# A change to a kernel

A Trainium2 kernel in raw Bass. Each change is traced through the code before it is run; then its result is given, and at the end why.

## The inputs

The reference program's inputs, by name, type and shape:

~~~text
x: float32 [32, 128, 128]
ctx_768: float32 [32, 128, 96]
L0_xattn_ln1_g: float32 [128]
L0_xattn_ln1_b: float32 [128]
L0_xattn_Wq1: float32 [128, 1024]
L0_xattn_Wk1: float32 [128, 1024]
L0_xattn_Wv1: float32 [128, 1024]
L0_xattn_Wo1: float32 [1024, 128]
L0_xattn_bo1: float32 [128]
L0_xattn_ln2_g: float32 [128]
L0_xattn_ln2_b: float32 [128]
L0_xattn_Wq2: float32 [128, 1024]
L0_xattn_Wk2: float32 [96, 1024]
L0_xattn_Wv2: float32 [96, 1024]
L0_xattn_Wo2: float32 [1024, 128]
L0_xattn_bo2: float32 [128]
L0_xattn_ln3_g: float32 [128]
L0_xattn_ln3_b: float32 [128]
L0_xattn_Wp: float32 [128, 1024]
L0_xattn_bp: float32 [1024]
L0_xattn_Wf2: float32 [512, 128]
L0_xattn_bf2: float32 [128]
L1_xattn_Wq: float32 [128, 128]
L1_xattn_bq: float32 [128]
L1_xattn_Wk: float32 [96, 128]
L1_xattn_bk: float32 [128]
L1_xattn_Wv: float32 [96, 128]
L1_xattn_bv: float32 [128]
L1_xattn_Wo: float32 [128, 128]
L1_xattn_bo: float32 [128]
L1_xattn_ln_g: float32 [128]
L1_xattn_ln_b: float32 [128]
L1_xattn_W1: float32 [128, 512]
L1_xattn_b1: float32 [512]
L1_xattn_W2: float32 [512, 128]
L1_xattn_b2: float32 [128]
L2_xattn_Wq: float32 [128, 1024]
L2_xattn_Wk: float32 [96, 1024]
L2_xattn_Wv: float32 [96, 1024]
L2_xattn_Wo: float32 [1024, 128]
L2_xattn_bo: float32 [128]
L2_xattn_gamma: float32 [128]
L2_xattn_beta: float32 [128]
L3_xattn_Wq: float32 [128, 128]
L3_xattn_Wk: float32 [128, 96]
L3_xattn_Wv: float32 [128, 96]
L3_xattn_Wo: float32 [128, 128]
L3_xattn_bo: float32 [128]
~~~

## The kernel

This version passes the check below. Parts that the changes do not touch are left out, as marked.

~~~python
from contextlib import ExitStack
from dataclasses import dataclass
import concourse.bass as bass
from concourse import mybir
FP32 = mybir.dt.float32
ALU = mybir.AluOpType
ACT = mybir.ActivationFunctionType
AX = mybir.AxisListType
BATCHES, TOKENS, DIM = 32, 128, 128
CTX = 96
HEADS = 16
WIDE = 64
# ... lines 13 to 15 left out
FF_HIDDEN = 4 * DIM
BANK = 512
START_COUNT = 10
SLOT_HEADS = 8
# ... lines 20 to 36 left out
class At:
    def __init__(self, n, i=None):
        self.n, self.i = n, i
    def plus(self, k):
        return At(self.n + k, self.i)
    def times(self, per, k=0):
        if self.i is None:
            return per * self.n + k
        return self.i * per + (per * self.n + k)
    @property
    def index(self):
# ... lines 48 to 54 stand in the diff
        self.per_step = dict.fromkeys(seen, 0)
        for _, _, engine in order:
            self.per_step[engine] += 1
# ... lines 58 to 64 stand in the diff
                    self.at_fill.append((engine, seen[engine]))
    def count(self, name, at):
        base = self.nth[name, at.n]
        return base if at.i is None else at.i * self.per_step[self.engine[name]] + base
    def bank(self, name, at):
        return self.fill[name, at.n] % self.BANKS
    def before(self, name, at):
        n = self.fill[name, at.n] - self.BANKS
        if n < 0:
            return None
        engine, base = self.at_fill[n]
        return engine, (base if at.i is None else at.i * self.per_step[engine] + base)
def pipeline(engine, step, first, last, steady_first, steady_last, before_loop=lambda: None):
    count = (steady_last - steady_first + 1) // 2 * 2
    for t in range(first, steady_first):
        step(At(t))
    before_loop()
    with engine.Fori(0, count // 2) as turn:
        i = turn * 2
        step(At(steady_first, i))
        step(At(steady_first + 1, i))
    for t in range(steady_first + count, last + 1):
        step(At(t))
# ... lines 88 to 90 left out
def build(nc, a, out):
    ctx = ExitStack()
    with ctx:
        def sb(name, shape):
            return ctx.enter_context(nc.sbuf_tensor(name, shape, FP32))
        def sem(name):
            return ctx.enter_context(nc.semaphore(name))
        x = sb("x", [TOKENS, BATCHES, DIM])
        ctxT = sb("ctxT", [CTX + 1, BATCHES, TOKENS])
        ident = sb("ident", [128, 128])
        ones_row = CTX
        W = {}
# ... lines 103 to 105 left out
        for layer in ("L1", "L3"):
# ... lines 107 to 111 left out
        head_mask = sb("head_mask", [128, SLOT_HEADS])
        quad_mask = sb("quad_mask", [128, 4])
        wp = sb("wp", [DIM, 2 * FF_HIDDEN])
        wf2 = sb("wf2", [128, 4, DIM])
        w1 = sb("w1", [DIM, FF_HIDDEN])
        w2 = sb("w2", [128, 4, DIM])
        bp = sb("bp", [128, 8])
        b1 = sb("b1", [128, 4])
        norm = {n: (sb(f"{n}_g", [DIM, 1]), sb(f"{n}_b", [DIM, 1])) for n in ("ln1", "ln2", "ln3", "L1_ln", "L2_ln")}
# ... lines 121 to 126 stand in the diff
                W[layer, w] = first_layers.enter_context(nc.sbuf_tensor(f"{layer}_w{w}", shape, FP32))
        consts_ready = sem("consts_ready")
# ... lines 129 to 132 left out
        loaded = {g: sem(f"loaded_{g}") for g in groups}
        stored = sem("stored")
        loads = dict.fromkeys(loaded, 0)
        def load(queue, group, dst, src):
            loads[group] += 16
            queue.dma_start(dst, src).then_inc(loaded[group], 16)
# ... lines 139 to 167 left out
        def later_loads(sp, t):
# ... lines 169 to 209 left out
        def set_ones_row(pool, part):
            batches = slice(early * part, early * (part + 1))
            nc.gpsimd.memset(ctxT[ones_row:ones_row + 1, batches, :], 1.0).then_inc(ones_row_ready, 1)
            pool.wait_ge(ones_row_ready, part + 1)
        def set_masks(pool):
            nc.gpsimd.memset(head_mask[:, :], 1.0).then_inc(mask_ready, 1)
            steps = 1
# ... lines 217 to 227 left out
            pool.wait_ge(mask_ready, steps + 1)
        ALL = 16
        with nc.sbuf_tensor("ctx_rows", [TOKENS, BATCHES, CTX], FP32) as ctx_rows:
            with nc.allow_non_contiguous_dma(reason="a few hundred bias elements, once"):
                first = Layer("L0a", W["L0a", "q"], W["L0a", "k"], W["L0a", "v"], W["L0a", "o"], bias["L0a"],
                              scale=WIDE ** -0.5, kv_rows=DIM, norm=norm["ln1"], from_context=False,
                              norm_loaded=((loaded["ln1"], ALL * 2),),
# ... lines 235 to 237 left out
                second = Layer("L0b", W["L0b", "q"], W["L0b", "k"], W["L0b", "v"], W["L0b", "o"], bias["L0b"],
                               scale=WIDE ** -0.5, kv_rows=CTX, norm=norm["ln2"], norm_loaded=loaded_L0b,
                               qk_loaded=(loaded_L0b, ()), rest_loaded=loaded_L0b)
                setup = Setup(ctx_rows, ((loaded["ctx"], ALL),),
                              [(W["L3", w], W["L3", w + "T"], cols)
                               for w, cols in (("q", DIM), ("k", CTX), ("v", CTX), ("o", DIM))],
# ... lines 244 to 259 stand in the diff
        narrow = Layer("L3", W["L3", "qT"], W["L3", "kT"], W["L3", "vT"], W["L3", "oT"], bias["L3"],
                       scale=NARROW ** -0.5, kv_rows=CTX)
# ... lines 262 to 267 stand in the diff
    weights: list
# ... lines 269 to 275 stand in the diff
    SQUARES = TOKENS // SQUARE
    LANDED = 16 * SQUARES
    items = BATCHES * len(layers)
    first, last = -7, items
# ... lines 280 to 283 left out
    weights_step = items - 2
    by_pe = ((items - 2, 1), (items - 1, 0), (items - 1, 1))
    other_orders = {t: order[:8] + [(f"ctx{n}", 0, "act") for n in groups] + order[8:] for t, groups in turns.items()}
# ... lines 287 to 299 stand in the diff
        return at.n % BATCHES == 0 and at.i is None
    def batch(at):
        return at.times(1, -BATCHES * (at.n // BATCHES))
    with ExitStack() as ctx:
        def sb(tile, shape):
            return ctx.enter_context(nc.sbuf_tensor(f"{name}_{tile}", shape, FP32))
        def sem(signal):
            return ctx.enter_context(nc.semaphore(f"{name}_{signal}"))
        rows_h = sb("rows_h", [TOKENS, DIM])
        hT = sb("hT", [DIM, 2, 2, TOKENS])
# ... lines 310 to 318 left out
        stats = sb("stats", [TOKENS, 2, 6])
        wait_carrier = sb("wait_carrier", [TOKENS, 1])
        table_loader = sb("table_loader", [TOKENS, 1])
        moments = sb("moments", [TOKENS, 2, 2])
        var_eps = sb("var_eps", [TOKENS, 2, 1])
        rstd = sb("rstd", [TOKENS, 2, 1])
# ... lines 325 to 331 left out
        emptied = {"act": sem("ring_emptied_act"), "dve": sem("ring_emptied_dve")}
        stats_ready, moments_ready = sem("stats_ready"), sem("moments_ready")
        var_ready, rstd_ready = sem("var_ready"), sem("rstd_ready")
# ... lines 335 to 353 left out
        def bank(fill, at):
            return ring_banks[:, ring.bank(fill, at), :]
        def await_filled(engine, fill, at):
            engine.wait_ge(filled[ring.engine[fill]], ring.count(fill, at))
        def await_emptied(engine, fill, at):
            engine.wait_ge(emptied[ring.engine[fill]], ring.count(fill, at))
        def await_all(engine, ready):
            for semaphore, value in ready:
                engine.wait_ge(semaphore, value)
        def steps(engine, step, before_loop=lambda n: None):
# ... lines 364 to 417 left out
        def _(pe):
            keep_clock(nc, scores[:, 0, 0, 0, :], ident, START_COUNT)
            def start_fill(fill, at):
                before = ring.before(fill, at)
                if before:
                    pe.wait_ge(emptied[before[0]], before[1])
                return bank(fill, at)
            def filled_by(instruction, fill):
                instruction.then_inc(filled[ring.engine[fill]], 1)
# ... lines 427 to 500 left out
                filled_by(nc.tensor.transpose(start_fill("hT", at)[:, 0:TOKENS], rows_h[:, :], ident[:, :]), "hT")
# ... lines 502 to 510 left out
            def turn_context(at, n):
                if n == 0:
                    await_all(pe, setup.ctx_loaded)
# ... lines 514 to 518 left out
            def turn_weights(at):
                await_all(pe, setup.weights_loaded)
# ... lines 521 to 524 left out
            def step(t):
                if here(t, 2):
                    score(t.plus(2), 0)
                    score(t.plus(2), 1)
# ... lines 529 to 535 stand in the diff
                if here(t, 4):
                    queries_keys(t.plus(4), 0)
                    queries_keys(t.plus(4), 1)
                if t.i is None:
# ... lines 540 to 619 left out
        def _(dve):
# ... lines 621 to 651 left out
            def add_up(at):
                dve.wait_ge(exp_ready[1], at.times(1, 1))
                nc.vector.tensor_reduce(sums[:, :, 1, :], slot_probs(at, 1).rearrange("p (r i) k -> p r i k", r=2),
                                        AX.X, ALU.add).then_inc(sum_ready, 1)
# ... lines 656 to 663 left out
            def turn_squares(at, s):
# ... lines 665 to 667 left out
                nc.vector.transpose(squares[:, at.n % 2, :, SLOT_HEADS * s:SLOT_HEADS * (s + 1), :]
                                    .rearrange("p j h a -> p h j a"),
                                    slot_probs(at, s).rearrange("p h (j b) -> p h j b", b=SQUARE)
# ... lines 671 to 680 stand in the diff
                dve.wait_ge(x_bias_ready, at.times(1, 1))
                nc.vector.tensor_tensor(x[:, batch(at), :], bank("Wo", at)[:, 0:DIM], x_bias[:, at.n % 2, :],
                                        ALU.add).then_inc(emptied["dve"], 1)
            def turned_weights(at):
# ... lines 685 to 687 left out
                done.then_inc(emptied["dve"], 1)
            def turned_probs(at, n):
                await_filled(dve, f"T{n}", at)
                nc.vector.tensor_copy(turned_to(at, n), by_head(bank(f"T{n}", at))).then_inc(emptied["dve"], 1)
            def step(t):
                if here(t, 2):
# ... lines 694 to 700 stand in the diff
                if here(t, -1):
                    finish(t.plus(-1))
                if t.n == items - 3 and t.i is None:
# ... lines 704 to 707 left out
                if t.n == items - 1:
                    turned_probs(t, 2)
                if here(t, 1) and (t.i is not None or (t.n + 1, 1) not in by_pe):
# ... lines 711 to 719 stand in the diff
                    invert(t.plus(2), 1)
                if here(t, 2) and (t.i is not None or (t.n + 2, 0) not in by_pe):
                    turn_squares(t.plus(2), 0)
            def before_loop(n):
                if n == 0:
                    dve.wait_ge(*x_loaded["rest"])
            steps(dve, step, before_loop)
        @block.gpsimd
        def _(pool):
            def inverse_deviation(at):
                p = at.n % 2
                pool.wait_ge(moments_ready, at.times(1, 1))
                if at.n >= 2:
                    pool.wait_ge(rows_h_ready, at.times(1, -1))
                nc.gpsimd.tensor_tensor(var_eps[:, p, :], moments[:, p, 1:2], eps[:, :], ALU.add).then_inc(var_ready, 1)
# ... lines 735 to 744 left out
            def stage_context(at):
# ... lines 746 to 750 left out
                nc.gpsimd.tensor_copy(cT[:, at.n // 2 % 2, at.n % 2, :], ctxT[0:CTX, batch(at), :]).then_inc(cT_ready, 1)
            def divide(at, s):
                pool.wait_ge(inverted[s], at.times(1, 1))
                to = slot_probs(at, s).rearrange("p (r i) k -> p r i k", r=2)
                nc.gpsimd.tensor_tensor(to, to, inv_sum[:, :, s, :].unsqueeze(3)
                                        .to_broadcast([TOKENS, 2, GROUP, TOKENS]), ALU.mult).then_inc(divided, 1)
            def step(t):
                if here(t, 5) and layer_of(t.plus(5)).from_context:
                    stage_context(t.plus(5))
                if here(t, 1):
# ... lines 761 to 767 stand in the diff
                if t.i is None and t.n - min(turns) in range(4):
                    pool.wait_ge(divided, t.plus(2).times(2, 2))
                    setup.set_ones_row(pool, t.n - min(turns))
                if t.n == max(turns):
                    setup.set_masks(pool)
            def before_loop(n):
# ... lines 774 to 785 stand in the diff
    def here(at, lag):
        return 0 <= at.n + lag < BATCHES
    with ExitStack() as ctx:
        def sb(name, shape):
            return ctx.enter_context(nc.sbuf_tensor(f"{N.name}_{name}", shape, FP32))
        def sem(name):
            return ctx.enter_context(nc.semaphore(f"{N.name}_{name}"))
        rows_h = sb("rows_h", [TOKENS, DIM])
        hT = sb("hT", [DIM, 2, TOKENS])
# ... lines 795 to 801 left out
        oT = sb("oT", [128, TOKENS])
# ... lines 803 to 808 stand in the diff
        ring_banks = ctx.enter_context(nc.psum_tensor(f"{N.name}_ring", [128, Ring.BANKS, BANK], FP32))
        filled = {"act": sem("ring_filled_act"), "dve": sem("ring_filled_dve")}
        emptied = {"act": sem("ring_emptied_act"), "dve": sem("ring_emptied_dve")}
# ... lines 812 to 817 left out
        exp_ready = [sem("exp_ready_0"), sem("exp_ready_1")]
# ... lines 819 to 824 stand in the diff
        def await_filled(engine, name, at):
            engine.wait_ge(filled[ring.engine[name]], ring.count(name, at))
        def await_emptied(engine, name, at):
            engine.wait_ge(emptied[ring.engine[name]], ring.count(name, at))
        def steps(engine, step):
# ... lines 830 to 833 left out
        def _(pe):
            keep_clock(nc, scores[:, 0, 0, 0, :], ident, START_COUNT)
            for semaphore, value in waits:
                pe.wait_ge(semaphore, value)
            def start_fill(name, at):
                before = ring.before(name, at)
                if before:
                    pe.wait_ge(emptied[before[0]], before[1])
                return bank(name, at)
            def filled_by(instruction, name):
                instruction.then_inc(filled[ring.engine[name]], 1)
# ... lines 845 to 878 left out
            def weigh(name, at):
# ... lines 880 to 894 left out
                filled_by(last, name)
# ... lines 896 to 901 stand in the diff
                                           start=True, stop=True), "Wo")
            def step(t):
# ... lines 904 to 916 left out
                if here(t, 1):
# ... lines 918 to 923 stand in the diff
            steps(pe, step)
        @block.scalar
        def _(act):
            nc.scalar.activation(table_loader[:, :], ident[:, 0:1], ACT.Exp)
            def copied(to, src):
                nc.scalar.activation(to, src, ACT.Copy).then_inc(emptied["act"], 1)
# ... lines 930 to 941 left out
            def projections(at):
# ... lines 943 to 946 left out
                src = bank("qk", at)
# ... lines 948 to 964 left out
        def _(dve):
# ... lines 966 to 981 left out
            def subtract_maxima(at):
                nc.vector.tensor_tensor(probs[:, at.n % 2, 1, :, :],
                                        scores[:, 1, :, :, :].rearrange("p r i k -> p (r i) k"),
                                        row_max[:, 1, :].unsqueeze(2).to_broadcast([TOKENS, SLOT_HEADS, TOKENS]),
                                        ALU.subtract).then_inc(shifted, 1)
            def values(at):
                await_filled(dve, "v", at)
                nc.vector.tensor_copy(v[:, at.n % 2, :, :].rearrange("p g (j k) -> p g j k", k=SKEW)[:, :, :, 0:NARROW],
                                      bank("v", at)[:, 0:DIM].rearrange("p (g j d) -> p g j d", j=4, d=NARROW)
                                      ).then_inc(emptied["dve"], 1)
            def divide(at):
                await_filled(dve, "sum", at)
                nc.vector.reciprocal(invT[:, :], bank("sum", at)[:, 0:TOKENS]).then_inc(emptied["dve"], 1)
                await_emptied(dve, "sum", at)
                await_filled(dve, "PV", at)
                nc.vector.tensor_tensor(oT[:, :], bank("PV", at)[:, 0:TOKENS], invT[:, :],
                                        ALU.mult).then_inc(emptied["dve"], 1)
# ... lines 999 to 1004 stand in the diff
                                        ALU.add).then_inc(emptied["dve"], 1)
            def step(t):
                if here(t, 1):
                    row_maxima(t.plus(1), 0)
# ... lines 1009 to 1020 stand in the diff
        @block.gpsimd
        def _(pool):
            for semaphore, value in waits:
                pool.wait_ge(semaphore, value)
            def copy_rows(at):
                if at.n >= 1:
                    await_filled(pool, "hT", at.plus(-1))
                nc.gpsimd.tensor_copy(rows_h[:, :], x[:, at.index, :]).then_inc(rows_h_ready, 1)
            def stage_context(at):
                if at.n >= 2:
                    await_filled(pool, "v", at.plus(-2))
                nc.gpsimd.tensor_copy(cT[0:N.kv_rows, at.n % 2, :],
                                      ctxT[0:N.kv_rows, at.index, :]).then_inc(cT_ready, 1)
            def set_keys_apart(at):
                p = at.n % 2
                await_emptied(pool, "qk", at)
                nc.gpsimd.tensor_tensor(k_apart[:, p, :, :],
# ... lines 1038 to 1043 stand in the diff
                if here(t, 3) and not here(t, 1):
                    stage_context(t.plus(3))
                if here(t, 2):
# ... lines 1047 to 1052 stand in the diff
             ("n.T0", -3, "act"), ("n.T1", -3, "act"), ("w.Wo", -1, "dve"), ("n.T2", -3, "act"), ("n.T3", -3, "act"),
             ("n.iT", -3, "act"), ("w.q1", 2, "act"), ("n.hT", -1, "act"), ("w.k1", 2, "act"), ("n.PV", -3, "dve"),
             ("n.qk", -1, "act"), ("w.hT", 3, "dve"), ("w.v0", 1, "act"), ("n.Wo", -3, "dve"), ("w.v1", 1, "act"),
             ("n.v", -2, "act")]
    first, last = -4, BATCHES + 3
# ... lines 1058 to 1073 left out
    ring = Ring(order, range(first, last + 1), BATCHES,
# ... lines 1075 to 1080 left out
    def here(at, lag):
        return 0 <= at.n + lag < BATCHES
    with ExitStack() as ctx:
        def sb(name, shape):
            return ctx.enter_context(nc.sbuf_tensor(f"{W.name}{N.name}_{name}", shape, FP32))
        def sem(name):
            return ctx.enter_context(nc.semaphore(f"{W.name}{N.name}_{name}"))
# ... lines 1088 to 1098 left out
        stats = sb("stats", [TOKENS, 2, 6])
        wait_carrier = sb("wait_carrier", [TOKENS, 1])
        table_loader = sb("table_loader", [TOKENS, 1])
        moments = sb("moments", [TOKENS, 2, 2])
        var_eps = sb("var_eps", [TOKENS, 2, 1])
        rstd = sb("rstd", [TOKENS, 2, 1])
# ... lines 1105 to 1128 left out
        emptied = {"act": sem("ring_emptied_act"), "dve": sem("ring_emptied_dve")}
        stats_ready, moments_ready = sem("stats_ready"), sem("moments_ready")
        var_ready, rstd_ready = sem("var_ready"), sem("rstd_ready")
# ... lines 1132 to 1155 left out
        def bank(name, at):
            return ring_banks[:, ring.bank(name, at), :]
        def await_filled(engine, name, at):
            engine.wait_ge(filled[ring.engine[name]], ring.count(name, at))
# ... lines 1160 to 1181 left out
            def start_fill(name, at):
                before = ring.before(name, at)
                if before:
                    pe.wait_ge(emptied[before[0]], before[1])
                return bank(name, at)
            def filled_by(instruction, name):
                instruction.then_inc(filled[ring.engine[name]], 1)
# ... lines 1189 to 1839 left out
        def _(sp):
# ... lines 1841 to 1856 left out
            for t in range(first, last + 2):
# ... lines 1858 to 1863 left out
                if here(At(t), 1) and t + 1 != LAST_WIDE:
# ... lines 1865 to 1879 stand in the diff
        def sem(name):
            return ctx.enter_context(nc.semaphore(f"{layer}_{name}"))
        stats = sb("stats", [TOKENS, 2, SIZE, 6])
        wait_carrier = sb("wait_carrier", [TOKENS, 1])
        table_loader = sb("table_loader", [TOKENS, 1])
        moments = sb("moments", [TOKENS, 2, SIZE, 2])
# ... lines 1886 to 1892 stand in the diff
        gate_banks = ctx.enter_context(nc.psum_tensor(f"{layer}_gate", [128, GATE_BANKS, BANK], FP32))
        if gated:
            value_banks = ctx.enter_context(nc.psum_tensor(f"{layer}_value", [128, CHUNKS, BANK], FP32))
        out_bank = ctx.enter_context(nc.psum_tensor(f"{layer}_out", [128, BANK], FP32))
        turn_bank = ctx.enter_context(nc.psum_tensor(f"{layer}_turn", [128, BANK], FP32))
        stats_ready = sem("stats_ready")
        moments_ready = sem("moments_ready")
        var_ready = sem("var_ready")
        rstd_ready = sem("rstd_ready")
        rows_ready = sem("rows_ready")
        turned = sem("turned")
        hT_ready = sem("hT_ready")
# ... lines 1905 to 1911 left out
            base_sum = sem("base_sum")
# ... lines 1913 to 1919 stand in the diff
            return value_banks[:, c, 0:SIZE * TOKENS]
        @block.tensor
        def _(pe):
            keep_clock(nc, gate_banks[:, 0, 0:128], ident, START_COUNT)
# ... lines 1924 to 1938 stand in the diff
                            pe.wait_ge(gelu_ready, at.times(CHUNKS, c - 1))
                    elif at.n > 0:
                        pe.wait_ge(hidden_ready, at.times(CHUNKS, c - 3))
                    gate_col = FF_HIDDEN + 128 * c if gated else 128 * c
                    nc.tensor.matmul(gate_bank(c), w_in[:, gate_col:gate_col + 128], hT[:, at.n % 2, :],
                                     start=True, stop=True).then_inc(gate_full, 1)
                    if gated:
                        if at.n > 0:
                            pe.wait_ge(hidden_ready, at.times(CHUNKS, c - 3))
                        nc.tensor.matmul(value_bank(c), w_in[:, 128 * c:128 * c + 128],
                                         hT[:, at.n % 2, :], start=True, stop=True).then_inc(value_full, 1)
            def contract(at):
# ... lines 1951 to 1953 left out
                for k in range(SIZE):
                    for c in range(CHUNKS):
                        last = nc.tensor.matmul(out_bank[:, 128 * k:128 * (k + 1)],
                                                hidden[:, at.n % 2, c, 128 * k:128 * (k + 1)], w_out[:, c, :],
# ... lines 1958 to 1968 stand in the diff
            steps(pe, step)
        @block.scalar
        def _(act):
            nc.scalar.activation(table_loader[:, :], eps[:, :], ACT.Gelu)
            for semaphore, value in waits:
                act.wait_ge(semaphore, value)
            def activate(at):
                for c in range(CHUNKS):
                    act.wait_ge(gate_full, at.times(CHUNKS, c + 1))
                    if gated:
                        if at.n > 0:
                            act.wait_ge(hidden_ready, at.times(CHUNKS, c - 3))
                        nc.scalar.activation(gelu[:, c, :], gate_bank(c), ACT.Gelu,
                                             bias=b_in[:, CHUNKS + c:CHUNKS + c + 1]).then_inc(gelu_ready, 1)
                    else:
                        if at.n >= 2:
                            act.wait_ge(out_full, at.times(1, -1))
                        nc.scalar.activation(hidden[:, at.n % 2, c, :], gate_bank(c), ACT.Gelu,
                                             bias=b_in[:, c:c + 1]).then_inc(hidden_ready, 1)
# ... lines 1988 to 1990 left out
            steps(act, step)
        @block.vector
        def _(dve):
            for semaphore, value in waits:
# ... lines 1995 to 2019 stand in the diff
            def gate(at):
                for c in range(CHUNKS):
                    dve.wait_ge(value_full, at.times(CHUNKS, c + 1))
                    dve.wait_ge(gelu_ready, at.times(CHUNKS, c + 1))
                    nc.vector.scalar_tensor_tensor(hidden[:, at.n % 2, c, :], value_bank(c),
                                                   b_in[:, c:c + 1], gelu[:, c, :], ALU.add,
                                                   ALU.mult).then_inc(hidden_ready, 1)
            def finish(at):
                dve.wait_ge(out_full, at.times(1, 1))
                dve.wait_ge(base_ready, at.times(SIZE, SIZE))
                nc.vector.tensor_tensor(x[:, bass.ds(at.times(SIZE), SIZE), :],
# ... lines 2031 to 2047 stand in the diff
            steps(dve, step)
        @block.gpsimd
        def _(pool):
# ... lines 2051 to 2063 stand in the diff
                if at.n >= 2:
                    pool.wait_ge(out_added, at.times(1, -1))
                for k in range(SIZE):
                    row = base[:, at.n % 2, k, :]
                    if add_src:
                        nc.gpsimd.tensor_tensor(row, x[:, at.times(SIZE, k), :], src[:, at.times(SIZE, k), :],
                                                ALU.add).then_inc(base_sum, 1)
                        pool.wait_ge(base_sum, at.times(SIZE, k + 1))
                        nc.gpsimd.tensor_tensor(row, row, bias_out[:, :], ALU.add).then_inc(base_ready, 1)
                    else:
# ... lines 2074 to 2080 stand in the diff
            steps(pool, step)
def kernel(**inputs):
# ... lines 2083 to 2097 left out
~~~

## The check

Each version is built for the chip and then run in the instruction-level simulator with its race detector on. The run must end, and the outputs must be finite and agree with the reference within bounds. A version can fail by a data race, a semaphore race, a deadlock, NaN or inf, wrong values, a read of memory that it has not written, or a refusal by the build. The simulator fills memory that was never written with NaN and refuses most reads of bytes that still belong to an earlier tile. The race detector takes semaphore waits and drains, with what follows from them, as order. Queue order serves between TensorE's matmuls and transposes, except in the row-tile case below; on another engine it does not order a compute instruction's write after an earlier compute instruction's read, whatever the distance. It also counts as data races, when nothing orders them, two engines on one PSUM bank and 32-partition quadrant, reads included; two matmuls from different row tiles of one tiling mode into one bank and quadrant; and two Pool instructions in which different Q7 cores both read or both write the same 16 partitions, the cores being counted from each operand's start partition. A wait on an engine's compute instruction covers its earlier compute instructions. Most reads of SBUF or PSUM bytes last written under another tensor's name are refused, padding included.

## Change 1, to the kernel above

~~~diff
--- before.py
+++ after.py
@@ -48,7 +48,7 @@
         return self.times(1)
 class Ring:
     BANKS = 4
-    def __init__(self, order, steps, batches, other_orders):
+    def __init__(self, order, steps, batches, other_orders, beyond={}):
         self.batches = batches
         self.nth, self.fill, self.at_fill = {}, {}, []
         seen = {"act": 0, "dve": 0}
@@ -58,7 +58,7 @@
         self.engine = {name: engine for fills in (order, *other_orders.values()) for name, _, engine in fills}
         for step in steps:
             for name, lag, engine in other_orders.get(step, order):
-                if 0 <= step + lag < batches:
+                if 0 <= step + lag < batches + beyond.get(name, 0):
                     seen[engine] += 1
                     self.nth[name, step + lag] = seen[engine]
                     self.fill[name, step + lag] = len(self.at_fill)
@@ -121,6 +121,7 @@
         bias = {n: sb(f"bias_{n}", [128, DIM]) for n in ("L0a", "L0b", "L0ff", "L1", "L1ff", "L2", "L3")}
         minus_half = sb("minus_half", [128, 1])
         eps = sb("eps", [128, 1])
+        ff_hT = sb("ff_hT", [DIM, Front.GROUPS, Front.SIZE * TOKENS])
         first_layers = ctx.enter_context(ExitStack())
         for layer in ("L0a", "L0b"):
             for w, shape in (("q", [DIM, INNER]), ("k", [DIM, INNER]), ("v", [DIM, INNER]), ("o", [128, INNER // 128, DIM])):
@@ -244,16 +245,18 @@
                               ((loaded["L3"], ALL * 5),), set_ones_row, set_masks)
                 wide_attention(nc, "L0", [first, second], x,
                                {0: (loaded["x_first"], ALL), 2: (loaded["x_early"], ALL), "rest": (loaded["x"], ALL)},
-                               ctxT, ident, minus_half, eps, setup, later_loads)
-                assert loads["L0b"] == ALL * 7
+                               ctxT, ident, minus_half, eps, setup, later_loads,
+                               Front(ff_hT, norm["ln3"], ((loaded["L0ff"], ALL * 6),)))
+                assert loads["L0b"] == ALL * 7 and loads["L0ff"] == ALL * 6
         first_layers.close()
-        feed_forward(nc, "L0ff", x, x, wp, wf2, bp, bias["L0ff"], norm["ln3"], ident, minus_half, eps, gated=True,
+        feed_forward(nc, "L0ff", x, x, wp, wf2, bp, bias["L0ff"], norm["ln3"], ident, minus_half, eps, ff_hT, gated=True,
                      waits=[(loaded["L0ff"], loads["L0ff"])])
         with nc.sbuf_tensor("y", [TOKENS, BATCHES, DIM], FP32) as y:
             text = Layer("L1", W["L1", "q"], W["L1", "k"], W["L1", "v"], W["L1", "o"], bias["L1"],
                          scale=NARROW ** -0.5, kv_rows=CTX + 1, q_bias=bq)
-            narrow_attention(nc, text, x, y, ctxT, ident, quad_mask, [(loaded["L1"], loads["L1"])])
-            feed_forward(nc, "L1ff", x, y, w1, w2, b1, bias["L1ff"], norm["L1_ln"], ident, minus_half, eps, gated=False,
+            narrow_attention(nc, text, x, y, ctxT, ident, quad_mask, minus_half, eps,
+                             [(loaded["L1"], loads["L1"])], Front(ff_hT, norm["L1_ln"], ()))
+            feed_forward(nc, "L1ff", x, y, w1, w2, b1, bias["L1ff"], norm["L1_ln"], ident, minus_half, eps, ff_hT, gated=False,
                          waits=[(loaded["L1"], loads["L1"])])
         wide = Layer("L2", W["L2", "q"], W["L2", "k"], W["L2", "v"], W["L2", "o"], bias["L2"], scale=1.0,
                      kv_rows=CTX, norm=norm["L2_ln"], out_scale=WIDE ** -0.5)
@@ -262,6 +265,15 @@
         wide_and_narrow(nc, wide, narrow, x, ctxT, ident, minus_half, eps, quad_mask,
                         [(loaded["L2"], loads["L2"]), (loaded["L3"], loads["L3"])], (out_dram, stored))
 @dataclass
+class Front:
+    GROUPS = 2
+    SIZE = 2
+    hT: object
+    norm: tuple
+    norm_loaded: tuple
+    def of(self, n):
+        return self.hT[:, n // self.SIZE, TOKENS * (n % self.SIZE):TOKENS * (n % self.SIZE + 1)]
+@dataclass
 class Setup:
     ctx_rows: object
     ctx_loaded: tuple
@@ -269,7 +281,8 @@
     weights_loaded: tuple
     set_ones_row: object
     set_masks: object
-def wide_attention(nc, name, layers, x, x_loaded, ctxT, ident, minus_half, eps, setup, sync_program):
+def wide_attention(nc, name, layers, x, x_loaded, ctxT, ident, minus_half, eps, setup, sync_program,
+                   front):
     order = [("v0", 1, "act"), ("v1", 1, "act"), ("hT", 5, "dve"), ("Wo", -1, "dve"), ("qa", 4, "act"),
              ("ka", 4, "act"), ("qb", 4, "act"), ("kb", 4, "act"), ("PV0", 0, "act"), ("PV1", 0, "act")]
     SQUARE = 32
@@ -287,13 +300,16 @@
     other_orders[items - 3] = order[:9] + [("T2", 1, "dve"), ("T3", 1, "act")] + order[9:]
     other_orders[items - 2] = order + [("T0", 1, "act"), ("T1", 1, "dve"), ("weights", 0, "dve")]
     other_orders[items - 1] = order[:9] + [("T2", 0, "dve"), ("T3", 0, "act")] + order[9:]
-    ring = Ring(order, range(first, last + 1), items, other_orders)
+    front_items = front.GROUPS * front.SIZE
+    ring = Ring(order, range(first, last + 1), items, other_orders, {"hT": front_items})
     chunks = INNER // 128
     half_rows = 64
     GROUP = 4
     PAIR = 2 * TOKENS
     def here(at, lag):
         return 0 <= at.n + lag < items
+    def here_h(at, lag):
+        return 0 <= at.n + lag < items + front_items
     def layer_of(at):
         return layers[at.n // BATCHES]
     def starts_layer(at):
@@ -529,7 +545,7 @@
                 if here(t, 1):
                     values(t.plus(1), 0)
                     values(t.plus(1), 1)
-                if here(t, 5):
+                if here_h(t, 5):
                     transpose_h(t.plus(5))
                 if here(t, -1):
                     project_out(t.plus(-1))
@@ -671,10 +687,12 @@
                                     ).then_inc(squares_turned, 1)
             def turned_h(at):
                 await_filled(dve, "hT", at)
-                norm = layer_of(at).norm
+                last_stage = at.n >= items
+                norm = front.norm if last_stage else layer_of(at).norm
                 if starts_layer(at):
-                    await_all(dve, layer_of(at).norm_loaded)
-                nc.vector.tensor_scalar(hT[:, at.n // 2 % 2, at.n % 2, :], bank("hT", at)[:, 0:TOKENS],
+                    await_all(dve, front.norm_loaded if last_stage else layer_of(at).norm_loaded)
+                to = front.of(at.n - items) if last_stage else hT[:, at.n // 2 % 2, at.n % 2, :]
+                nc.vector.tensor_scalar(to, bank("hT", at)[:, 0:TOKENS],
                                         norm[0][:, :], norm[1][:, :], ALU.mult, ALU.add).then_inc(emptied["dve"], 1)
             def finish(at):
                 await_filled(dve, "Wo", at)
@@ -694,7 +712,7 @@
                     row_maxima(t.plus(2), 0)
                     negate_maxima(t.plus(2))
                     row_maxima(t.plus(2), 1)
-                if here(t, 5):
+                if here_h(t, 5):
                     turned_h(t.plus(5))
                 if here(t, 2):
                     subtract_maxima(t.plus(2))
@@ -711,9 +729,9 @@
                     turn_squares(t.plus(1), 1)
                 if here(t, 2):
                     invert(t.plus(2), 0)
-                if here(t, 6):
+                if here_h(t, 6):
                     normalise(t.plus(6))
-                if here(t, 7):
+                if here_h(t, 7):
                     statistics(t.plus(7))
                 if here(t, 2):
                     add_up(t.plus(2))
@@ -761,7 +779,7 @@
                     add_bias(t.plus(1))
                 if here(t, 2):
                     divide(t.plus(2), 0)
-                if here(t, 7):
+                if here_h(t, 7):
                     inverse_deviation(t.plus(7))
                 if here(t, 2):
                     divide(t.plus(2), 1)
@@ -774,12 +792,15 @@
                 if n == 1:
                     await_emptied(pool, "ctx7", At(max(turns)))
             steps(pool, step, before_loop)
-def narrow_attention(nc, N, x, dst, ctxT, ident, head_mask, waits):
+def narrow_attention(nc, N, x, dst, ctxT, ident, head_mask, minus_half, eps, waits, front):
     order = [("T0", 0, "act"), ("T1", 0, "act"), ("Wo", -1, "dve"), ("T2", 0, "act"), ("T3", 0, "act"),
              ("qk", 2, "act"), ("v", 1, "dve"), ("hT", 3, "dve"), ("sum", 0, "dve"), ("PV", 0, "dve")]
     first, last = -3, BATCHES
     steady_first, steady_last = 3, BATCHES - 4
-    ring = Ring(order, range(first, last + 1), BATCHES, {})
+    front_first = BATCHES - 3
+    front_steps = range(front_first, front_first + front.GROUPS)
+    ring = Ring(order, range(first, last + 1), BATCHES,
+                {t: order[:8] + [(f"front{t - front_first}", 0, "dve")] + order[8:] for t in front_steps})
     GROUP = 4
     QUAD = DIM // 4
     SKEW = QUAD + NARROW
@@ -803,6 +824,12 @@
         probs = sb("probs", [TOKENS, 2, 2, SLOT_HEADS, TOKENS])
         probsT = sb("probsT", [TOKENS, HEADS, TOKENS])
         table_loader = sb("table_loader", [TOKENS, 1])
+        stats = sb("stats", [TOKENS, front.SIZE, 6])
+        wait_carrier = sb("wait_carrier", [TOKENS, 1])
+        moments = sb("moments", [TOKENS, front.SIZE, 2])
+        var_eps = sb("var_eps", [TOKENS, front.SIZE])
+        rstd = sb("rstd", [TOKENS, front.SIZE])
+        front_rows = sb("front_rows", [TOKENS, front.SIZE, DIM])
         row_max = sb("row_max", [TOKENS, 2, SLOT_HEADS])
         neg_max = sb("neg_max", [TOKENS, SLOT_HEADS])
         scores = ctx.enter_context(nc.psum_tensor(f"{N.name}_scores", [TOKENS, 2, 2, GROUP, TOKENS], FP32))
@@ -819,6 +846,11 @@
         keys_apart = sem("keys_apart")
         cleared = sem("cleared")
         ones_ready = sem("ones_ready")
+        stats_ready = sem("stats_ready")
+        moments_ready = sem("moments_ready")
+        var_ready = sem("var_ready")
+        rstd_ready = sem("rstd_ready")
+        front_rows_ready = sem("front_rows_ready")
         block = ctx.enter_context(nc.Block())
         def bank(name, at):
             return ring_banks[:, ring.bank(name, at), :]
@@ -896,6 +928,12 @@
             def transpose_h(at):
                 pe.wait_ge(rows_h_ready, at.times(1, 1))
                 filled_by(nc.tensor.transpose(start_fill("hT", at)[:, 0:TOKENS], rows_h[:, :], ident[:, :]), "hT")
+            def transpose_front(at, g):
+                pe.wait_ge(front_rows_ready, front.SIZE * (g + 1))
+                to = start_fill(f"front{g}", at)
+                for k in range(front.SIZE):
+                    last = nc.tensor.transpose(to[:, TOKENS * k:TOKENS * (k + 1)], front_rows[:, k, :], ident[:, :])
+                filled_by(last, f"front{g}")
             def project_out(at):
                 await_emptied(pe, "PV", at)
                 filled_by(nc.tensor.matmul(start_fill("Wo", at)[:, 0:DIM], oT[:, :], N.wo[:, :],
@@ -918,6 +956,8 @@
                     values(t.plus(1))
                 if here(t, 3):
                     transpose_h(t.plus(3))
+                if t.i is None and t.n in front_steps:
+                    transpose_front(t, t.n - front_first)
                 if here(t, 0):
                     weigh("sum", t)
                     weigh("PV", t)
@@ -999,6 +1039,30 @@
             def turned_h(at):
                 await_filled(dve, "hT", at)
                 nc.vector.tensor_copy(hT[:, at.n % 2, :], bank("hT", at)[:, 0:TOKENS]).then_inc(emptied["dve"], 1)
+            def front_statistics(g):
+                for k in range(front.SIZE):
+                    if k == 0 and g >= 1:
+                        dve.wait_ge(front_rows_ready, front.SIZE * g)
+                    nc.vector.bn_stats(stats[:, k, :], dst[:, front.SIZE * g + k, :]).then_inc(stats_ready, 1)
+                for k in range(front.SIZE):
+                    if k == 0:
+                        dve.wait_ge(stats_ready, front.SIZE * (g + 1))
+                        nc.vector.memset(wait_carrier[:, :], 0.0)
+                    nc.vector.bn_aggr(moments[:, k, :], stats[:, k, :]).then_inc(moments_ready, 1)
+            def front_normalise(at, g):
+                dve.wait_ge(moments_ready, front.SIZE * (g + 1))
+                dve.wait_ge(rstd_ready, g + 1)
+                if g >= 1:
+                    await_filled(dve, f"front{g - 1}", at.plus(-1))
+                for k in range(front.SIZE):
+                    nc.vector.tensor_scalar(front_rows[:, k, :], dst[:, front.SIZE * g + k, :],
+                                            moments[:, k, 0:1], rstd[:, k:k + 1],
+                                            ALU.subtract, ALU.mult).then_inc(front_rows_ready, 1)
+            def front_turned(at, g):
+                await_filled(dve, f"front{g}", at)
+                nc.vector.tensor_scalar(front.hT[:, g, :], bank(f"front{g}", at)[:, 0:front.SIZE * TOKENS],
+                                        front.norm[0][:, :], front.norm[1][:, :],
+                                        ALU.mult, ALU.add).then_inc(emptied["dve"], 1)
             def finish(at):
                 await_filled(dve, "Wo", at)
                 nc.vector.tensor_tensor(dst[:, at.index, :], bank("Wo", at)[:, 0:DIM], N.bias[:, :],
@@ -1009,12 +1073,18 @@
                     negate_maxima(t.plus(1))
                 if here(t, -1):
                     finish(t.plus(-1))
+                if t.i is None and t.n in front_steps:
+                    front_normalise(t, t.n - front_first)
                 if here(t, 1):
                     row_maxima(t.plus(1), 1)
                     subtract_maxima(t.plus(1))
                     values(t.plus(1))
                 if here(t, 3):
                     turned_h(t.plus(3))
+                if t.i is None and t.n in front_steps:
+                    front_turned(t, t.n - front_first)
+                if t.i is None and t.n + 1 in front_steps:
+                    front_statistics(t.n + 1 - front_first)
                 if here(t, 0):
                     divide(t)
             steps(dve, step)
@@ -1038,6 +1108,16 @@
                                         kT[:, p, :].unsqueeze(1).to_broadcast([128, GROUP, TOKENS]),
                                         head_mask[:, :].unsqueeze(2).to_broadcast([128, GROUP, TOKENS]),
                                         ALU.mult).then_inc(keys_apart, 1)
+            def front_inverse_deviation(g):
+                pool.wait_ge(moments_ready, front.SIZE * (g + 1))
+                if g >= 1:
+                    pool.wait_ge(front_rows_ready, front.SIZE * g)
+                nc.gpsimd.tensor_tensor(var_eps[:, :], moments[:, :, 1],
+                                        eps[:, :].to_broadcast([TOKENS, front.SIZE]), ALU.add).then_inc(var_ready, 1)
+                pool.wait_ge(var_ready, g + 1)
+                nc.gpsimd.tensor_tensor(rstd[:, :], var_eps[:, :],
+                                        minus_half[:, :].to_broadcast([TOKENS, front.SIZE]),
+                                        ALU.pow).then_inc(rstd_ready, 1)
             def step(t):
                 if here(t, 3):
                     copy_rows(t.plus(3))
@@ -1047,6 +1127,8 @@
                     set_keys_apart(t.plus(2))
                 if here(t, 3) and here(t, 1):
                     stage_context(t.plus(3))
+                if t.i is None and t.n + 1 in front_steps:
+                    front_inverse_deviation(t.n + 1 - front_first)
             steps(pool, step)
 def wide_and_narrow(nc, W, N, x, ctxT, ident, minus_half, eps, head_mask, waits, store):
     order = [("w.PV0", -1, "act"), ("w.PV1", -1, "act"), ("w.q0", 2, "act"), ("w.k0", 2, "act"),
@@ -1865,15 +1947,17 @@
                     away(At(t + 1), 0)
                     back(At(t + 1), 0)
             sp.wait_ge(stored, 16 * BATCHES)
-def feed_forward(nc, layer, x, src, w_in, w_out, b_in, bias_out, norm, ident, minus_half, eps, *, gated, waits):
+def feed_forward(nc, layer, x, src, w_in, w_out, b_in, bias_out, norm, ident, minus_half, eps, hT, *, gated, waits):
     SIZE = 2
     GROUPS = BATCHES // SIZE
     CHUNKS = FF_HIDDEN // 128
     GATE_BANKS = 2 if gated else CHUNKS
     add_src = src is not x
-    stats_first = (-2, -1) if gated else (-2,)
+    READY = Front.GROUPS
     def here(at, lag):
         return 0 <= at.n + lag < GROUPS
+    def here_h(at, lag):
+        return READY <= at.n + lag < GROUPS
     with ExitStack() as ctx:
         def sb(name, shape):
             return ctx.enter_context(nc.sbuf_tensor(f"{layer}_{name}", shape, FP32))
@@ -1886,7 +1970,6 @@
         var_eps = sb("var_eps", [TOKENS, 2, SIZE])
         rstd = sb("rstd", [TOKENS, 2, SIZE])
         rows_h = sb("rows_h", [TOKENS, SIZE, DIM])
-        hT = sb("hT", [DIM, 2, SIZE * TOKENS])
         gelu = sb("gelu", [128, CHUNKS, SIZE * TOKENS]) if gated else None
         hidden = sb("hidden", [128, 2, CHUNKS, SIZE * TOKENS])
         base = sb("base", [TOKENS, 2, SIZE, DIM])
@@ -1913,7 +1996,7 @@
         base_ready = sem("base_ready")
         block = ctx.enter_context(nc.Block())
         def steps(engine, step):
-            pipeline(engine, step, -3, GROUPS - 1, 1 if gated else 2, GROUPS - 4)
+            pipeline(engine, step, -1, GROUPS - 1, 1 if gated else 2, GROUPS - 4)
         def gate_bank(c):
             return gate_banks[:, c % GATE_BANKS, 0:SIZE * TOKENS]
         def value_bank(c):
@@ -1924,15 +2007,16 @@
             for semaphore, value in waits:
                 pe.wait_ge(semaphore, value)
             def transpose_rows(at):
-                pe.wait_ge(rows_ready, at.times(SIZE, SIZE))
-                if at.n >= 1:
-                    pe.wait_ge(hT_ready, at.times(1, 0))
+                pe.wait_ge(rows_ready, at.times(SIZE, SIZE - SIZE * READY))
+                if at.n > READY:
+                    pe.wait_ge(hT_ready, at.times(1, -READY))
                 for k in range(SIZE):
                     last = nc.tensor.transpose(turn_bank[:, 128 * k:128 * (k + 1)], rows_h[:, k, :],
                                                ident[:, :])
                 last.then_inc(turned, 1)
             def expand(at):
-                pe.wait_ge(hT_ready, at.times(1, 1))
+                if at.n >= READY:
+                    pe.wait_ge(hT_ready, at.times(1, 1 - READY))
                 for c in range(CHUNKS):
                     if gated:
                         if at.n > 0 or c >= 2:
@@ -1958,11 +2042,9 @@
                                                 start=c == 0, stop=c == CHUNKS - 1)
                 last.then_inc(out_full, 1)
             def step(t):
-                if t.n == -1:
-                    transpose_rows(t.plus(2))
                 if here(t, 1):
                     expand(t.plus(1))
-                if here(t, 2) and t.n != -1:
+                if here_h(t, 2):
                     transpose_rows(t.plus(2))
                 if here(t, 0):
                     contract(t)
@@ -1995,25 +2077,25 @@
                 dve.wait_ge(semaphore, value)
             def statistics(at):
                 for k in range(SIZE):
-                    if k == 0 and at.n >= 2:
-                        dve.wait_ge(rstd_ready, at.times(1, -1))
+                    if k == 0 and at.n >= READY + 2:
+                        dve.wait_ge(rstd_ready, at.times(1, -1 - READY))
                     nc.vector.bn_stats(stats[:, at.n % 2, k, :], src[:, at.times(SIZE, k), :]).then_inc(stats_ready, 1)
                 for k in range(SIZE):
                     if k == 0:
-                        dve.wait_ge(stats_ready, at.times(SIZE, SIZE))
+                        dve.wait_ge(stats_ready, at.times(SIZE, SIZE - SIZE * READY))
                         nc.vector.memset(wait_carrier[:, :], 0.0)
                     nc.vector.bn_aggr(moments[:, at.n % 2, k, :], stats[:, at.n % 2, k, :]).then_inc(moments_ready, 1)
             def normalise(at):
-                dve.wait_ge(moments_ready, at.times(SIZE, SIZE))
-                dve.wait_ge(rstd_ready, at.times(1, 1))
-                if at.n >= 1:
-                    dve.wait_ge(turned, at.times(1, 0))
+                dve.wait_ge(moments_ready, at.times(SIZE, SIZE - SIZE * READY))
+                dve.wait_ge(rstd_ready, at.times(1, 1 - READY))
+                if at.n > READY:
+                    dve.wait_ge(turned, at.times(1, -READY))
                 for k in range(SIZE):
                     nc.vector.tensor_scalar(rows_h[:, k, :], src[:, at.times(SIZE, k), :],
                                             moments[:, at.n % 2, k, 0:1], rstd[:, at.n % 2, k:k + 1],
                                             ALU.subtract, ALU.mult).then_inc(rows_ready, 1)
             def scale_turned(at):
-                dve.wait_ge(turned, at.times(1, 1))
+                dve.wait_ge(turned, at.times(1, 1 - READY))
                 nc.vector.tensor_scalar(hT[:, at.n % 2, :], turn_bank[:, 0:SIZE * TOKENS],
                                         norm[0][:, :], norm[1][:, :],
                                         ALU.mult, ALU.add).then_inc(hT_ready, 1)
@@ -2031,17 +2113,15 @@
                                         out_bank[:, 0:SIZE * DIM].rearrange("p (k d) -> p k d", k=SIZE),
                                         base[:, at.n % 2, :, :], ALU.add).then_inc(out_added, 1)
             def step(t):
-                if t.n in stats_first:
+                if t.n == -1:
                     statistics(t.plus(3))
-                if here(t, 2):
+                if here_h(t, 2):
                     normalise(t.plus(2))
-                if t.n == -1:
-                    scale_turned(t.plus(2))
                 if gated and here(t, 1):
                     gate(t.plus(1))
-                if here(t, 2) and t.n != -1:
+                if here_h(t, 2):
                     scale_turned(t.plus(2))
-                if here(t, 3) and t.n not in stats_first:
+                if here_h(t, 3) and t.n != -1:
                     statistics(t.plus(3))
                 if here(t, 0):
                     finish(t)
@@ -2051,13 +2131,13 @@
             for semaphore, value in waits:
                 pool.wait_ge(semaphore, value)
             def inverse_deviation(at):
-                pool.wait_ge(moments_ready, at.times(SIZE, SIZE))
+                pool.wait_ge(moments_ready, at.times(SIZE, SIZE - SIZE * READY))
                 p = at.n % 2
-                if at.n >= 2:
-                    pool.wait_ge(rows_ready, at.times(SIZE, -SIZE))
+                if at.n >= READY + 2:
+                    pool.wait_ge(rows_ready, at.times(SIZE, -SIZE - SIZE * READY))
                 nc.gpsimd.tensor_tensor(var_eps[:, p, :], moments[:, p, :, 1],
                                         eps[:, :].to_broadcast([TOKENS, SIZE]), ALU.add).then_inc(var_ready, 1)
-                pool.wait_ge(var_ready, at.times(1, 1))
+                pool.wait_ge(var_ready, at.times(1, 1 - READY))
                 nc.gpsimd.tensor_tensor(rstd[:, p, :], var_eps[:, p, :], minus_half[:, :].to_broadcast([TOKENS, SIZE]),
                                         ALU.pow).then_inc(rstd_ready, 1)
             def residual(at):
@@ -2074,7 +2154,7 @@
                         nc.gpsimd.tensor_tensor(row, x[:, at.times(SIZE, k), :], bias_out[:, :],
                                                 ALU.add).then_inc(base_ready, 1)
             def step(t):
-                if here(t, 3):
+                if here_h(t, 3):
                     inverse_deviation(t.plus(3))
                 if here(t, 1):
                     residual(t.plus(1))
~~~

### Trace

1. The diff, hunk by hunk.
- `Ring` gains `beyond`, which extends the item range of a named fill.
- `build` adds `ff_hT` [128, 2, 256] FP32, 2 KiB per partition, and passes `Front` objects.
- `wide_attention`: `hT` fills, `statistics`, `inverse_deviation`, `normalise`, `transpose_h` and `turned_h` run for items 64..67. The results go to `front.of(0..3)`.
- `narrow_attention`: ring fills `front0` and `front1` at steps 29 and 30. New are `stats`, `wait_carrier`, `moments`, `var_eps`, `rstd`, `front_rows`, five semaphores, three DVE functions, one PE function and one Pool function.
- `feed_forward`: `hT` becomes a parameter, groups 0 and 1 come ready, norm counts shift by READY = 2, and steps start at -1.

2. Wide ring, last steps. `items` = 64 and the steps are -7..64. With `beyond` 4, hT at lag 5 is filled while step + 5 < 68, so up to step 62, item 67. `batch(at)` for 64..67 gives 64 - 64 = 0 up to 3. Is x final by then? Item 32 finishes at step 33 and `statistics(64)` runs at step 57; item 35 finishes at 36 and is read at 60. Both writes and reads are on DVE, with many completed waits between them. `starts_layer` at n = 64 is true, and `last_stage` picks `front.norm_loaded` before `layer_of` is evaluated, so no index of `layers` overruns there. The bodies of `statistics` and `normalise` are left out.

3. Do the wide fills cycle? Step 61 is v0 v1 hT Wo PV0 T2 T3 PV1 (fills 0..7). Step 62 is v0 v1 hT Wo PV0 PV1 T0 T1 weights (8..16). hT (10) needs T3 (6) emptied by ACT; T0 (14) needs hT (10), which DVE empties in `turned_h` ahead of `finish`; T1 (15) needs Wo (11), emptied by `finish` ahead of DVE's copy of T1. In step 61, T3 (6) needs hT (2) and PV1 (7) needs Wo (3), both emptied before DVE reaches T2. No cycle shows in the printed lines, and DVE empties in ring order.

4. Does the `L0ff` wait at item 64 end? It asks for 96 and the assert pins six loads. Their issue points in `later_loads` are left out.

5. Narrow, operands. `front_rows` transposes go into `to[:, 128k:128(k+1)]`, 256 columns of one 512-column bank. Scores take 4 banks and the ring 4, so PSUM holds 8. The new Pool function touches only `moments`, `eps`, `minus_half`, `var_eps` and `rstd`, all in SBUF. These are legal. Ring order at 29 is T0 T1 Wo T2 T3 qk v front0 sum PV (hT for 32 is absent), and DVE's code order Wo, v, front, sum, PV matches.

6. Narrow, which step issues each front call? The conditions are:
`if t.i is None and t.n in front_steps:` for `front_normalise`, `transpose_front`, `front_turned`;
`if t.i is None and t.n + 1 in front_steps:` for `front_statistics` and `front_inverse_deviation`.
`front_first = BATCHES - 3` = 29, so `front_steps` = {29, 30}. Statistics for group 0 needs an unrolled step with t.n = 28, and for group 1 one with t.n = 29.

7. Is step 28 unrolled? `steady_first, steady_last = 3, BATCHES - 4` gives 3 and 28. In `pipeline`, `count = (28 - 3 + 1) // 2 * 2` = 26. The prologue is t = -3..2. The loop makes 13 turns with `At(3, i)` and `At(4, i)`: first trip 3, 4; middle trip (turn 6) 15, 16; last trip (turn 12) 27, 28. The tail is `range(29, 33)`, so 29..32. Step 28 is therefore `At(4, 24)`: `t.i` is a register value and `t.n` is 4. The condition is false when the loop body is traced. In the prologue t.n + 1 is at most 3.
The body of narrow's `steps` is left out. The printed `steady_first, steady_last` pair is what it has to hand to `pipeline`, and the diff changes neither. Other bounds could alter this result.

8. Could another line issue `front_statistics(0)`? The only call passes `t.n + 1 - front_first`, and only t.n = 28 yields 0. At t.n = 29 it yields 1. So `front_statistics(0)` is never emitted, nor is Pool's `front_inverse_deviation(0)`.

9. Follow DVE into step 29. After `finish` of item 28 it reaches `front_normalise(At(29), 0)`:
`dve.wait_ge(moments_ready, front.SIZE * (g + 1))` waits for 2.
`moments_ready` is created anew in this function and only `bn_aggr` in `front_statistics` increments it. Its value is 0. The sole emitted call, for g = 1, stands later in the same step 29 on the same queue, behind this wait. DVE therefore waits on itself.
Pool at step 29 enters `front_inverse_deviation(1)`, waits `moments_ready` ≥ 4 and also stops. PE stops at `front_rows_ready` ≥ 2 in `transpose_front(29, 0)`, or earlier on a fill that DVE owes. No queue can move DVE on.

10. Would an earlier fault come first inside narrow? Up to step 28 no front instruction is issued, and the ring for steps before 29 is built from the unchanged `order`. Those steps behave as before.

11. `feed_forward`, gated. Steps are -1..15. `statistics(2)` runs at t = -1, `statistics(3)` at 0, `statistics(4)` at 1 with rstd_ready ≥ 4 - 3 = 1. `normalise(2)` waits moments_ready ≥ 4 + 2 - 4 = 2 and rstd_ready ≥ 1. Middle, n = 8: moments_ready ≥ 14, that is groups 2..8, seven groups of two. Last, n = 15: 28. The Pool wait at n = 4 is rows_ready ≥ 8 - 2 - 4 = 2. All agree.

12. Slot reuse in `ff_hT`: `scale_turned(2)` writes slot 0 after `turned` ≥ 1. That increment comes from PE's `transpose_rows(2)` at t = 0, behind `expand(0)` and `expand(1)`. A wait on the later PE instruction covers the earlier reads, so it closes. `expand(2)` waits hT_ready ≥ 1, supplied by that write. Groups 0 and 1 are written under the name `ff_hT` in the previous block, like x, which is also handed over between blocks with no named semaphore.

13. Space: 2 KiB per partition is added in the wide phases, and about 3.1 KiB in narrow. The totals cannot be formed because many tensors are left out.

14. Ranking. The missing `front_statistics(0)` leaves DVE at `moments_ready` ≥ 2 with value 0, on every schedule. The wide and feed-forward parts show no fault in printed lines, and the race checks meet nothing earlier. The forecast is a hang in narrow attention at step 29.

Verdict before the run: it deadlocks (chance of passing: 6 in 100).

### Result

The version deadlocked.

~~~text
DeadlockException: Deadlock detected!
simulate(): machine quiescent with 17 timeline(s) still parked — deadlock:
  core 0 I-7213: parked on SemWait { wait: SyncWait { sync_type: semaphore, id: 181, ant_name: Some("L1_front_rows_ready"), wait_mode: sem_ge_imm, wait_value: Some(2), wait_reg: None }, receive_overhead_ns: 12 }
  core 0 I-7586: parked on SemWait { wait: SyncWait { sync_type: semaphore, id: 171, ant_name: Some("L1_shifted"), wait_mode: sem_ge_imm, wait_value: Some(31), wait_reg: None }, receive_overhead_ns: 8 }
  core 0 I-7800: parked on SemWait { wait: SyncWait { sync_type: semaphore, id: 178, ant_name: Some("L1_moments_ready"), wait_mode: sem_ge_imm, wait_value: Some(2), wait_reg: None }, receive_overhead_ns: 11 }
[cut]
~~~

## Trying a fix

Steps 7 to 9 found it: `L1_moments_ready` parked at 2 is DVE's wait, and `L1_front_rows_ready` at 2 is PE's. `L1_shifted` at 31 is downstream; the message is cut. `front_first = BATCHES - 2` puts both statistics calls, steps 29 and 30, in the unrolled tail.

~~~diff
--- before.py
+++ after.py
@@ -798,5 +798,5 @@
     first, last = -3, BATCHES
     steady_first, steady_last = 3, BATCHES - 4
-    front_first = BATCHES - 3
+    front_first = BATCHES - 2
     front_steps = range(front_first, front_first + front.GROUPS)
     ring = Ring(order, range(first, last + 1), BATCHES,
~~~

The tail is 29 to 32, so statistics run at 29 and 30 and the front fills at 30 and 31, each producer one step ahead. The ring follows from `front_steps`. At 30, front0 reuses the bank of Wo; at 31, front1 reuses that of T1, and both are emptied earlier. No memory is added. The remaining risk is a fault in the left-out PE or ACT lines, or in the L1 feed-forward, which has not yet been reached. Chance of passing: 88 in 100.

The patched version passed the check.

The run confirms that the patched version ends with outputs within bounds, so the front calls, the ring and the `L1` feed-forward hold in the check; it was not run on a chip. The patch cures the fault and keeps the change whole, giving up only one step of lead for both front groups. `steady_last = BATCHES - 5` would be another place, with a loop to step 26 and a tail from 27, but no run tested it.

## Why change 1 failed

The deciding rule comes from the code: `pipeline` traces its loop body once, with `t.i` a register value, so a guard on `t.i is None` drops every step that the loop covers. Before the change narrow attention issued no front call and had no wait on its results, so no wait there depended on the statistics calls that the loop drops at step 28. A chip would hang too, since the emitted program holds no earlier increment of that semaphore.

The trace in hindsight. Steps 6 to 9 decided it, and they hold. Step 7 rested on the left-out body of `steps`, and the results support the bounds it assumed. Step 9 left two places open for PE, and the message settles them in favour of `front_rows_ready`; its claim that Pool stops at `moments_ready` 4 is not among the printed waits. Steps 2 and 4 left bodies and load points unseen; the first run reached `L1`, so the `L0ff` wait ended, and the patched version's pass clears the rest for the check.

To carry over. When a change adds calls guarded by `t.i is None` at fixed step numbers, list the steps that the hardware loop covers and check that every producer step, here one before the first consumer step, falls in the unrolled part.
